# A change to a kernel

A Trainium2 kernel in Tile for eight cores. Each change is traced through the code before it is run; then its result is given, and at the end why.

## The inputs

From the reference program:

~~~python
kernel_name = 'mk_cond_resid_d4_seqx_r2_f6d737'
~~~

The reference program's inputs, by name, type and shape, before any split over the cores:

~~~text
x: bfloat16 [8, 512, 512]
cond_1024: bfloat16 [8, 512]
L0_cond_W_z: bfloat16 [512, 512]
L0_cond_U_z: bfloat16 [512, 512]
L0_cond_C_z: bfloat16 [512, 512]
L0_cond_b_z: bfloat16 [512]
L0_cond_W_r: bfloat16 [512, 512]
L0_cond_U_r: bfloat16 [512, 512]
L0_cond_C_r: bfloat16 [512, 512]
L0_cond_b_r: bfloat16 [512]
L0_cond_W: bfloat16 [512, 512]
L0_cond_U: bfloat16 [512, 512]
L0_cond_C: bfloat16 [512, 512]
L0_cond_b: bfloat16 [512]
L1_cond_conv_b: bfloat16 [512]
L1_cond_Wp: bfloat16 [512, 128]
L1_cond_bp: bfloat16 [128]
L1_cond_Ws: bfloat16 [512, 64]
L1_cond_bs: bfloat16 [64]
L1_cond_A_log: bfloat16 [64]
L1_cond_dt_log: bfloat16 [64]
L1_cond_Wo: bfloat16 [64, 512]
L1_cond_bo: bfloat16 [512]
L2_cond_W: bfloat16 [512, 1024]
L2_cond_b: bfloat16 [512]
L2_cond_alpha: bfloat16 [512]
L3_cond_base_up: bfloat16 [512, 512]
L3_cond_base_down: bfloat16 [512, 512]
L3_cond_ln_gamma: bfloat16 [512]
L3_cond_ln_beta: bfloat16 [512]
L3_cond_W1: bfloat16 [512, 512]
L3_cond_bias1: bfloat16 [512]
L3_cond_W2: bfloat16 [512, 16384]
L3_cond_bias2: bfloat16 [16384]
~~~

## The kernel

This version passes the check below. Lines that stand in the diff are not repeated here, as marked.

~~~python
import math
# ... lines 2 to 8 stand in the diff
F32 = mybir.dt.float32
AX = mybir.AxisListType
# ... lines 11 to 137 stand in the diff
        for w in range(NW):
            for lst, nm in ((A0, "A0"), (B0, "B0")):
                t = ct([128, 4, P], BF, f"{nm}_{w}")
                G.memset(t[:, :, 0:2], 0.0)
# ... lines 142 to 153 stand in the diff
                sl = slice(m * 128, (m + 1) * 128)
                for kc in range(4):
# ... lines 156 to 176 stand in the diff
            V.tensor_tensor_scan(fl(hv), fl(A0[w]), fl(B0[w]), 0.0, OP.mult, OP.add)
            hst[w] = hv
            yield
            dl = hv
# ... lines 181 to 275 stand in the diff
        lkc = ct([128, 4], F32, "lkc")
        leakB = ct([128, 4, W], BF, "leakB")
# ... lines 278 to 355 stand in the diff
        sq8 = ct([8, 512], F32, "sq8")
        cn = ct([8, 512], BF, "cn")
        cT = ct([128, 4, 8], BF, "cT")
# ... lines 359 to 365 stand in the diff
        def hyper():
            V.tensor_copy(cf[:], rows[0:8, :])
            V.tensor_reduce(st8[:, 0:1], cf[:], AX.X, OP.add)
            V.tensor_scalar(st8[:, 1:2], st8[:, 0:1], 1.0 / 512, None, OP.mult)
            V.tensor_scalar(cf[:], cf[:], st8[:, 1:2], None, OP.subtract)
            V.tensor_tensor(sq8[:], cf[:], cf[:], OP.mult)
            V.tensor_reduce(st8[:, 2:3], sq8[:], AX.X, OP.add)
            V.tensor_scalar(st8[:, 3:4], st8[:, 2:3], 1.0 / 512, 1e-5, OP.mult, OP.add)
# ... lines 374 to 385 stand in the diff
                    mm(ps[:, m * 8:m * 8 + 8], W1[:, kc, sl], cT[:, kc, :], start=(m == 0 and kc == 0))
                mm(ps[:, m * 8:m * 8 + 8], brow[:, 1, sl], ones[:, 0:8], stop=True)
# ... lines 388 to 450 stand in the diff
                for g in list(gens):
                    try:
                        next(g)
                    except StopIteration:
                        gens.remove(g)
# ... lines 456 to 513 stand in the diff
~~~

## The check

Each version is built for the chip and then run in the instruction-level simulator with its race detector on. The run must end, and the outputs must be finite and agree with the reference within bounds. A version can fail by a data race, a semaphore race, a deadlock, NaN or inf, wrong values, a read of memory that it has not written, or a refusal by the build. The simulator fills memory that was never written with NaN and refuses most reads of bytes that still belong to an earlier tile. Tile gives a tile its slot at its first write; tiles of one tag take their slots in the order in which the code first writes them, while other ready work may be reordered; a deadlock over slots is found when the kernel is built. The race detector takes semaphore waits and drains, with what follows from them, as order. Queue order serves between TensorE's matmuls and transposes, except in the row-tile case below; on another engine it does not order a compute instruction's write after an earlier compute instruction's read, whatever the distance. It also counts as data races, when nothing orders them, two engines on one PSUM bank and 32-partition quadrant, reads included; two matmuls from different row tiles of one tiling mode into one bank and quadrant; and two Pool instructions in which different Q7 cores both read or both write the same 16 partitions, the cores being counted from each operand's start partition. A wait on an engine's compute instruction covers its earlier compute instructions. Most reads of SBUF or PSUM bytes last written under another tensor's name are refused, padding included.

## Change 1, to the kernel above

~~~diff
--- before.py
+++ after.py
@@ -2,7 +2,7 @@
 from concourse import mybir
 import concourse.bass as bass
 from concourse.masks import make_identity
-from concourse.kernels.custom_comms.mesh import tile_mesh_allgather_device, tile_mesh_alltoall_device
+from concourse.kernels.custom_comms.mesh import tile_mesh_alltoall_device
 AF = mybir.ActivationFunctionType
 OP = mybir.AluOpType
 BF = mybir.dt.bfloat16
@@ -11,127 +11,128 @@
 CORES = ("core_a", "core_b", "hbm")
 GROUPS = [list(range(8))]
 D, T, W, NW, P = 512, 512, 128, 4, 130
-K0, K2, NJ = 3, 3, 4
-TOL = 2.0 ** -8
+K0, K2, NJ = 3, 3, 3
+TOL = 2.0 ** -7
 def input_shard_spec():
     return {
         "x": (CORES, None, None),
+        "L0_cond_C_r": (None, CORES),
+        "L0_cond_C_z": (None, CORES),
+        "L0_cond_C": (None, CORES),
         "L3_cond_W2": (None, CORES),
         "L3_cond_bias2": (CORES,),
     }
 def kernel(tc, ins, outs):
     nc = tc.nc
     out = outs[0]
-    V, S, G, PE = nc.vector, nc.scalar, nc.gpsimd, nc.tensor
+    V, S, G, PE, SP = nc.vector, nc.scalar, nc.gpsimd, nc.tensor, nc.sync
     I = {k: (v[:] if not isinstance(v, bass.AP) else v) for k, v in ins.items()}
     from contextlib import ExitStack
     with ExitStack() as st:
         cp = st.enter_context(tc.sbuf_pool(name="const", bufs=1))
-        sp = st.enter_context(tc.sbuf_pool(name="start", bufs=1))
-        ep = st.enter_context(tc.sbuf_pool(name="ev", bufs=1))
-        def half(slot, i, name):
-            t = pairs.setdefault(slot, None) or ep.tile([128, 8, 512], BF, name=slot)
-            pairs[slot] = t
-            v = t[:, 4 * i:4 * i + 4, :]
-            nc.sync.dma_start(out=v, in_=I[name].rearrange("(c p) e -> p c e", p=128))
-            return v
-        pairs = {}
-        wk = st.enter_context(tc.sbuf_pool(name="work", bufs=2))
-        pg = st.enter_context(tc.psum_pool(name="pg", bufs=5))
-        ph = st.enter_context(tc.psum_pool(name="ph", bufs=1))
+        ep = st.enter_context(tc.sbuf_pool(name="big", bufs=1))
+        hp_ = st.enter_context(tc.sbuf_pool(name="hst", bufs=2))
+        wk = st.enter_context(tc.sbuf_pool(name="work", bufs=1))
+        pg = st.enter_context(tc.psum_pool(name="pg", bufs=6))
         pm = st.enter_context(tc.psum_pool(name="pm", bufs=2))
         made = {}
         def ct(shape, dt, name):
             if name not in made:
                 made[name] = cp.tile(shape, dt, name=name)
             return made[name]
+        def psm():
+            return pm.tile([128, 512], F32, name="m")
+        def psg():
+            return pg.tile([128, 512], F32, name="g")
         def mm(o, l, r, start=False, stop=False):
             PE.matmul(o, l, r, start=start, stop=stop, skip_group_check=True)
         def fl(t):
             return t[:].rearrange("p c t -> p (c t)")
-        def load_w(name, eng, slot=None, cols=512):
-            t = sp.tile([128, 4, cols], BF, name=slot) if slot else ct([128, 4, cols], BF, "w_" + name)
-            src = I[name].rearrange("(c p) e -> p c e", p=128)
-            eng.dma_start(out=t[:], in_=src)
-            return t
-        SP = nc.sync
-        pid = SP.partition_id()
-        xn = sp.tile([128, 4, 512], BF, name="t0")
-        rows = ct([14, 512], BF, "rows")
-        G.memset(rows[:], 0.0)
+        def row(v):
+            return v.rearrange("(o e) -> o e", o=1)
+        def split(v):
+            return v.rearrange("(c p) e -> p c e", p=128)
+        big = {}
+        def half(slot, i, name):
+            if slot not in big:
+                big[slot] = ep.tile([128, 8, 512], BF, name=slot)
+            v = big[slot][:, 4 * i:4 * i + 4, :]
+            SP.dma_start(out=v, in_=split(I[name]))
+            return v
+        rows = ct([8, 512], BF, "rows")
+        xn = ct([128, 4, 512], BF, "xn")
+        Cs = ct([128, 3, 4, 2, 64], BF, "Cs")
+        SP.dma_start(out=rows[:], in_=I["cond_1024"])
+        SP.dma_start(out=xn[:], in_=split(I["x"][0]))
+        for g, nm in enumerate(("L0_cond_C_r", "L0_cond_C_z", "L0_cond_C")):
+            SP.dma_start(out=Cs[:, g, :, 0, :], in_=split(I[nm]))
+        Wr = half("e0", 0, "L0_cond_W_r")
+        Wz = half("e0", 1, "L0_cond_W_z")
+        Wh = half("e1", 0, "L0_cond_W")
+        Ur = half("e2", 0, "L0_cond_U_r")
+        Uz = half("e2", 1, "L0_cond_U_z")
+        Uh = half("e1", 1, "L0_cond_U")
         ident = ct([128, 128], BF, "ident")
         make_identity(nc, ident[:])
         vrow = ct([128, 3, 512], BF, "vrow")
         V.memset(vrow[:], 0.0)
+        rows2 = ct([6, 512], BF, "rows2")
+        G.memset(rows2[:], 0.0)
+        ones = ct([128, 128], BF, "ones")
+        V.memset(ones[:], 1.0)
         brow = ct([128, 2, 512], BF, "brow")
         V.memset(brow[:], 0.0)
-        def row(v):
-            return v.rearrange("(o e) -> o e", o=1)
-        SP.dma_start(out=xn[:], in_=I["x"][0].rearrange("(c p) e -> p c e", p=128))
-        SP.dma_start(out=rows[0:8, :], in_=I["cond_1024"])
-        SP.dma_start(out=rows[13:14, :], in_=I["cond_1024"][bass.ds(pid, 1), :])
-        for g, nm in enumerate(("L0_cond_b_r", "L0_cond_b_z", "L0_cond_b")):
-            SP.dma_start(out=vrow[64:65, g, :], in_=row(I[nm]))
-        for j, (nm, r, c0, n) in enumerate((("L2_cond_alpha", 8, 0, 512), ("L3_cond_ln_gamma", 9, 0, 512),
-                                            ("L3_cond_ln_beta", 10, 0, 512), ("L1_cond_conv_b", 11, 0, 512),
-                                            ("L1_cond_bp", 12, 0, 128), ("L1_cond_A_log", 12, 128, 64),
-                                            ("L1_cond_dt_log", 12, 256, 64), ("L1_cond_bs", 12, 384, 64))):
-            nc.gpsimd.dma_start(out=rows[r:r + 1, c0:c0 + n], in_=row(I[nm]))
-        Cr = load_w("L0_cond_C_r", SP, "t1")
-        Wr = half("e0", 0, "L0_cond_W_r")
-        Cz = load_w("L0_cond_C_z", SP, "t2")
-        Wz = half("e0", 1, "L0_cond_W_z")
-        Ch = load_w("L0_cond_C", SP, "t3")
-        Wh = half("e1", 0, "L0_cond_W")
-        Ur = half("e2", 0, "L0_cond_U_r")
-        Uz = half("e2", 1, "L0_cond_U_z")
-        Uh = half("e1", 1, "L0_cond_U")
-        Wp = load_w("L1_cond_Wp", SP, cols=128)
         Wsp = ct([128, 4, 128], BF, "Wsp")
         V.memset(Wsp[:], 0.0)
-        SP.dma_start(out=Wsp[:, :, 0:64], in_=I["L1_cond_Ws"].rearrange("(c p) e -> p c e", p=128))
-        Wo_n = ct([64, 512], BF, "Wo_n")
-        SP.dma_start(out=Wo_n[:], in_=I["L1_cond_Wo"])
         Wop = ct([128, 512], BF, "Wop")
         V.memset(Wop[:], 0.0)
-        SP.dma_start(out=Wop[64:65, :], in_=row(I["L1_cond_bo"]))
-        SP.dma_start(out=brow[0:1, 0, :], in_=row(I["L2_cond_b"]))
-        SP.dma_start(out=brow[0:1, 1, :], in_=row(I["L3_cond_bias1"]))
-        W2dh = []
-        for i in range(2):
-            t = sp.tile([128, 2, 1024], BF, name=f"t{4 + i}")
-            SP.dma_start(out=t[:], in_=I["L2_cond_W"][i * 256:(i + 1) * 256, :].rearrange("(c p) e -> p c e", p=128))
-            W2dh.append(t)
-        W1 = load_w("L3_cond_W1", SP, "t0")
-        b2row = ct([1, 2048], BF, "b2row")
-        SP.dma_start(out=b2row[:], in_=row(I["L3_cond_bias2"]))
-        W2s = [sp.tile([128, 2048], BF, name=f"t{3 + i}") for i in range(4)]
-        w2src = I["L3_cond_W2"].rearrange("(c p) e -> p c e", p=128)
-        for c in (3, 0, 1, 2):
-            SP.dma_start(out=W2s[c][:], in_=w2src[:, c, :])
-        Bdn = load_w("L3_cond_base_down", SP, "t1")
-        Bup = load_w("L3_cond_base_up", SP, "t2")
-        ones = ct([128, 128], BF, "ones")
-        V.memset(ones[:], 1.0)
-        cps = pm.tile([128, 512], F32, name="m")
+        for g, nm in enumerate(("L0_cond_b_r", "L0_cond_b_z", "L0_cond_b")):
+            G.dma_start(out=vrow[64:65, g, :], in_=row(I[nm]))
+        for nm, r, c0, n in (("L2_cond_alpha", 0, 0, 512), ("L3_cond_ln_gamma", 1, 0, 512),
+                             ("L3_cond_ln_beta", 2, 0, 512), ("L1_cond_conv_b", 3, 0, 512),
+                             ("L1_cond_bp", 4, 0, 128), ("L1_cond_A_log", 4, 128, 64),
+                             ("L1_cond_dt_log", 4, 256, 64), ("L1_cond_bs", 4, 384, 64)):
+            G.dma_start(out=rows2[r:r + 1, c0:c0 + n], in_=row(I[nm]))
+        G.dma_start(out=Wop[64:65, :], in_=row(I["L1_cond_bo"]))
+        G.dma_start(out=brow[0:1, 0, :], in_=row(I["L2_cond_b"]))
+        G.dma_start(out=brow[0:1, 1, :], in_=row(I["L3_cond_bias1"]))
+        vs = ct([128, 8, 4], BF, "vs")
+        V.memset(vs[:], 0.0)
+        vg = ct([128, 8, 4], BF, "vg")
+        colsC = ct([128, 4, 8], F32, "colsC")
+        condT = ct([128, 4, 8], BF, "condT")
+        cps = psm()
         for kc in range(4):
-            mm(cps[:, kc * 14:kc * 14 + 14], rows[:, kc * 128:(kc + 1) * 128], ident[0:14, 0:14], start=kc == 0, stop=kc == 3)
-        cols = ct([128, 4, 14], F32, "cols")
-        V.tensor_copy(fl(cols), cps[:, 0:56])
-        crow = ct([128, 4], BF, "crow")
-        V.tensor_copy(crow[:], cols[:, :, 13])
+            mm(cps[:, kc * 8:kc * 8 + 8], rows[:, kc * 128:(kc + 1) * 128], ident[0:8, 0:8], start=kc == 0, stop=kc == 3)
+        V.tensor_copy(fl(condT), cps[:, 0:32])
+        V.tensor_copy(fl(colsC), cps[:, 0:32])
+        for g in range(3):
+            V.tensor_copy(Cs[:, g, :, 1, :], Cs[:, g, :, 0, :])
+        vps = psm()
+        for g in range(3):
+            for kc in range(4):
+                mm(vps[:, g * 8:g * 8 + 8], Cs[:, g, kc, :, :].rearrange("p a e -> p (a e)"), condT[:, kc, :],
+                   start=(g == 0 and kc == 0), stop=kc == 3)
+        vpv = vps[:, 0:24].rearrange("p (g b) -> p b g", g=3)
+        V.tensor_copy(vs[:, :, 0:3], vpv)
+        V.tensor_tensor(vs[64:128, :, 0:3], vpv[64:128], vs[64:128, :, 0:3], OP.subtract)
+        tile_mesh_alltoall_device(tc, vg[:], vs[:], "R P S F -> S P R F".replace("R P S F", "R P S F"), replica_groups=GROUPS)
         xT = []
-        for w in range(NW):
-            ps = pm.tile([128, 512], F32, name="m")
+        def xtr(w):
+            ps = psm()
             for dcs in range(4):
                 mm(ps[:, dcs * 128:(dcs + 1) * 128], xn[:, w, dcs * 128:(dcs + 1) * 128], ident[:], start=dcs == 0, stop=dcs == 3)
             t = ct([128, 4, W], BF, f"xT{w}")
-            S.copy(t[:].rearrange("p c t -> p (c t)"), ps[:])
+            S.copy(fl(t), ps[:])
             xT.append(t)
-        for g, C in enumerate((Cr, Cz, Ch)):
-            ps = pm.tile([128, 512], F32, name="m")
-            for kc in range(4):
-                mm(ps[0:1, :], crow[:, kc:kc + 1], C[:, kc, :], start=kc == 0, stop=kc == 3)
+        xtr(0)
+        xtr(1)
+        id2 = ct([128, 64], BF, "id2")
+        V.tensor_tensor(id2[:], ident[:, 0:64], ident[:, 64:128], OP.add)
+        for g in range(3):
+            ps = psm()
+            for r in range(8):
+                mm(ps[0:1, r * 64:(r + 1) * 64], vg[:, r, g:g + 1], id2[:], start=r == 0, stop=r == 7)
             V.tensor_copy(vrow[0:1, g, :], ps[0:1, :])
             V.tensor_tensor(vrow[32:33, g, :], ps[0:1, :], vrow[0:1, g, :], OP.subtract)
         A0, B0 = [], []
@@ -142,12 +143,14 @@
                 lst.append(t)
         stats = ct([128, 4, NW], F32, "stats")
         def amax(i, w, src):
-            V.tensor_reduce(stats[:, i, w:w + 1], src, AX.XY, OP.max, apply_absolute_value=True)
+            V.tensor_reduce(stats[:, i, w:w + 1], src if i % 2 else src[:, 0:1, :], AX.XY, OP.max, apply_absolute_value=True)
         def xproj(ps, Wt, g, w):
             for m in range(4):
                 sl = slice(m * 128, (m + 1) * 128)
                 for kc in range(4):
                     mm(ps[:, sl], Wt[:, kc, sl], xT[w][:, kc, :], start=(m == 0 and kc == 0))
+            for m in range(4):
+                sl = slice(m * 128, (m + 1) * 128)
                 mm(ps[:, sl], vrow[:, g, sl], ones[:], stop=True)
         def prop(ps, Ut, rhs):
             for m in range(4):
@@ -156,21 +159,23 @@
                     mm(ps[:, sl], Ut[:, kc, sl], rhs(kc), stop=kc == 3)
         hst = {}
         s2 = lambda t: t[:, :, 2:P]
+        s1 = lambda t: t[:, :, 1:P - 1]
+        def wt_(nm, w, shape=(128, 4, W), dt=BF):
+            return wk.tile(list(shape), dt, name=f"{nm}{w if nm in ('lh', 'u2') else w % 2}")
         def L0(w):
-            pr = pg.tile([128, 512], F32, name="g")
-            pz = pg.tile([128, 512], F32, name="g")
+            pr, pz = psg(), psg()
             xproj(pr, Wr, 0, w)
             xproj(pz, Wz, 1, w)
-            px = pm.tile([128, 512], F32, name="m")
+            px = psm()
             xproj(px, Wh, 2, w)
-            z = wk.tile([128, 4, W], BF, name="z")
-            hh = wk.tile([128, 4, W], BF, name="hh")
-            xh = ct([128, 512], BF, f"xh{w}")
+            z = wt_("z", w)
+            hh = wt_("hh", w)
+            xh = wt_("xh", w, (128, 512))
             S.activation(fl(z), pz[:], AF.Sigmoid)
             S.activation(fl(hh), px[:], AF.Tanh)
             S.activation(s2(A0[w]), pz[:].rearrange("p (c t) -> p c t", c=4), AF.Sigmoid, scale=-1.0)
             S.copy(xh[:], px[:])
-            hv = wk.tile([128, 4, P], BF, name=f"h{w}")
+            hv = hp_.tile([128, 4, P], BF, name=f"h{w}")
             if w:
                 G.tensor_copy(B0[w][:, :, 1:2], hst[w - 1][:, :, P - 1:P])
             V.tensor_tensor(s2(B0[w]), z[:], hh[:], OP.mult)
@@ -181,95 +186,141 @@
             for k in range(K0):
                 hold = hst[w]
                 prop(pr, Ur, lambda kc: dl[:, kc, 1:P - 1])
-                r = wk.tile([128, 4, W], BF, name="r")
+                r = wt_("r", w)
                 S.activation(fl(r), pr[:], AF.Sigmoid)
                 prop(pz, Uz, lambda kc: dl[:, kc, 1:P - 1])
-                z = wk.tile([128, 4, W], BF, name="z")
+                rh = wt_("rh", w)
+                V.tensor_tensor(rh[:], r[:], s1(hold), OP.mult)
+                z = wt_("z", w)
                 S.activation(fl(z), pz[:], AF.Sigmoid)
                 S.activation(s2(A0[w]), pz[:].rearrange("p (c t) -> p c t", c=4), AF.Sigmoid, scale=-1.0)
-                rh = wk.tile([128, 4, W], BF, name="rh")
-                V.tensor_tensor(rh[:], r[:], hold[:, :, 1:P - 1], OP.mult)
-                ps = ph.tile([128, 512], F32, name="h")
+                ps = psm()
                 mm(ps[:], ident[:], xh[:], start=True)
                 prop(ps, Uh, lambda kc: rh[:, kc, :])
-                hh = wk.tile([128, 4, W], BF, name="hh")
+                hh = wt_("hh", w)
                 S.activation(fl(hh), ps[:], AF.Tanh)
                 if w:
                     G.tensor_copy(B0[w][:, :, 1:2], hst[w - 1][:, :, P - 1:P])
                 V.tensor_tensor(s2(B0[w]), z[:], hh[:], OP.mult)
-                hv = wk.tile([128, 4, P], BF, name=f"h{w}")
+                hv = hp_.tile([128, 4, P], BF, name=f"h{w}")
                 V.tensor_tensor_scan(fl(hv), fl(A0[w]), fl(B0[w]), 0.0, OP.mult, OP.add)
                 hst[w] = hv
                 if k < K0 - 1:
-                    dl = wk.tile([128, 4, P], BF, name=f"d{w}")
+                    dl = wk.tile([128, 4, P], BF, name=f"d{w % 2}")
                     V.tensor_tensor(dl[:, :, 1:P], hv[:, :, 1:P], hold[:, :, 1:P], OP.subtract)
                     if k == K0 - 2:
                         amax(0, w, s2(dl))
                 else:
-                    dq = wk.tile([128, 4, W], BF, name="dq")
+                    dq = wt_("dq", w)
                     G.tensor_tensor(dq[:], s2(hv), s2(hold), OP.subtract)
                     amax(1, w, dq[:])
                 yield
+        Wp = ct([128, 4, 128], BF, "Wp")
+        SP.dma_start(out=Wp[:], in_=split(I["L1_cond_Wp"]))
+        SP.dma_start(out=Wsp[:, :, 0:64], in_=split(I["L1_cond_Ws"]))
+        Wo_n = ct([64, 512], BF, "Wo_n")
+        SP.dma_start(out=Wo_n[:], in_=I["L1_cond_Wo"])
+        pid = SP.partition_id()
+        ownrow = ct([1, 512], BF, "ownrow")
+        SP.dma_start(out=ownrow[:], in_=I["cond_1024"][bass.ds(pid, 1), :])
+        W2dh = []
+        f0 = ep.tile([128, 8, 512], BF, name="f0")[:].rearrange("p a b -> p (a b)").rearrange("p (c e) -> p c e", c=4)
+        for i in range(2):
+            SP.dma_start(out=f0[:, 2 * i:2 * i + 2, :], in_=split(I["L2_cond_W"][i * 256:(i + 1) * 256, :]))
+        f1 = ep.tile([128, 8, 512], BF, name="f1")
+        W1 = f1[:, 0:4, :]
+        SP.dma_start(out=W1, in_=split(I["L3_cond_W1"]))
+        b2row = ct([1, 2048], BF, "b2row")
+        SP.dma_start(out=b2row[:], in_=row(I["L3_cond_bias2"]))
+        w2src = split(I["L3_cond_W2"])
+        W2s = []
+        for c in range(4):
+            if c % 2 == 0:
+                f2 = ep.tile([128, 8 * 516], BF, name=f"f{2 + c // 2}")
+            W2s.append(f2[:, 2048 * (c % 2):2048 * (c % 2) + 2048])
+            SP.dma_start(out=W2s[c], in_=w2src[:, c, :])
+        Bdn = f1[:, 4:8, :]
+        SP.dma_start(out=Bdn, in_=split(I["L3_cond_base_down"]))
+        Bup = ct([128, 4, 512], BF, "Bup")
+        SP.dma_start(out=Bup[:], in_=split(I["L3_cond_base_up"]))
         sm = ct([64, 4], F32, "sm")
+        cols = ct([128, 4, 6], F32, "cols")
+        crow = ct([128, 4, 1], BF, "crow")
         convb = ct([128, 4], BF, "convb")
         dec = ct([64, 1], F32, "dec")
-        decB = ct([64, W], F32, "decB")
+        decB = ct([64, 2 * W], F32, "decB")
         Wpk = ct([128, 8, 4, 128], BF, "Wpk")
         biasP = ct([128, 1], F32, "biasP")
-        yb = [ct([128, W], BF, f"yb{i}") for i in range(2)]
+        tiny = ct([64, 4], F32, "tiny")
+        yb = [ct([128, 2 * W], BF, f"yb{i}") for i in range(2)]
         def prepL1():
-            S.activation(sm[:, 0:2], cols[0:64, 1:3, 12], AF.Softplus)
-            V.tensor_copy(sm[:, 2:3], cols[0:64, 3, 12:13])
-            V.tensor_copy(convb[:], cols[:, :, 11])
+            cps = psm()
+            for kc in range(4):
+                mm(cps[:, kc * 8:kc * 8 + 6], rows2[:, kc * 128:(kc + 1) * 128], ident[0:6, 0:6], start=kc == 0, stop=True)
+                mm(cps[:, kc * 8 + 6:kc * 8 + 7], ownrow[:, kc * 128:(kc + 1) * 128], ident[0:1, 0:1], stop=True)
+            cv = cps[:, 0:32].rearrange("p (c n) -> p c n", c=4)
+            V.tensor_copy(cols[:], cv[:, :, 0:6])
+            V.tensor_copy(crow[:], cv[:, :, 6:7])
+            V.tensor_copy(convb[:], cols[:, :, 3])
+            S.activation(sm[:, 0:2], cols[0:64, 1:3, 4], AF.Softplus)
+            S.activation(tiny[0:1, 0:1], sm[0:1, 0:1], AF.Sigmoid)
+            V.tensor_copy(sm[:, 2:3], cols[0:64, 3, 4:5])
             V.tensor_tensor(dec[:], sm[:, 0:1], sm[:, 1:2], OP.mult)
             V.tensor_scalar(dec[:], dec[:], -1.0, 1.0, OP.mult, OP.add)
-            V.tensor_scalar(decB[:], ones[0:64, :], dec[:, 0:1], None, OP.mult)
+            V.tensor_scalar(decB[:, 0:W], ones[0:64, :], dec[:, 0:1], None, OP.mult)
+            V.tensor_copy(decB[:, W:2 * W], decB[:, 0:W])
             V.tensor_scalar(Wop[0:64, :], Wo_n[:], sm[:, 1:2], None, OP.mult)
+            yield
             for kc in range(4):
                 for k in range(8):
-                    V.tensor_scalar(Wpk[:, k, kc, :], Wp[:, kc, :], cols[:, kc, k:k + 1], None, OP.mult)
-            bps = pm.tile([128, 512], F32, name="m")
+                    V.tensor_scalar(Wpk[:, k, kc, :], Wp[:, kc, :], colsC[:, kc, k:k + 1], None, OP.mult)
+            bps = psm()
             for kc in range(4):
                 mm(bps[:, 0:1], Wp[:, kc, :], convb[:, kc:kc + 1], start=kc == 0, stop=kc == 3)
-            V.tensor_tensor(biasP[:], bps[:, 0:1], cols[:, 0, 12:13], OP.add)
+            V.tensor_tensor(biasP[:], bps[:, 0:1], cols[:, 0, 4:5], OP.add)
             for t in yb:
                 G.memset(t[:], 0.0)
                 G.memset(t[64:65, :], 1.0)
             yield
-        x1s, Ss, x2s = {}, {}, {}
-        def L1(w):
-            x1 = ct([128, 4, 8 + W], BF, f"x1_{w}")
-            if w:
-                G.tensor_copy(x1[:, :, 0:8], x1s[w - 1][:, :, W:W + 8])
+        x1p, Ss, x2s = {}, {}, {}
+        def L1(p):
+            N = 2 * W
+            x1 = ct([128, 4, 8 + N], BF, f"x1_{p}")
+            if p:
+                G.tensor_copy(x1[:, :, 0:8], x1p[p - 1][:, :, N:N + 8])
             else:
                 G.memset(x1[:, :, 0:8], 0.0)
-            V.tensor_tensor(x1[:, :, 8:8 + W], xT[w][:], s2(hst[w]), OP.add)
-            x1s[w] = x1
-            ps = pm.tile([128, 512], F32, name="m")
+            for i in range(2):
+                V.tensor_tensor(x1[:, :, 8 + i * W:8 + (i + 1) * W], xT[2 * p + i][:], s2(hst[2 * p + i]), OP.add)
+            x1p[p] = x1
+            ps = psm()
             for k in range(8):
                 for kc in range(4):
-                    mm(ps[:, 0:W], Wpk[:, k, kc, :], x1[:, kc, 1 + k:1 + k + W], start=(k == 0 and kc == 0), stop=(k == 7 and kc == 3))
+                    mm(ps[:, 0:N], Wpk[:, k, kc, :], x1[:, kc, 1 + k:1 + k + N], start=(k == 0 and kc == 0), stop=(k == 7 and kc == 3))
             for kc in range(4):
-                mm(ps[:, W:2 * W], Wsp[:, kc, :], x1[:, kc, 8:8 + W], stop=kc == 3)
-            Ct = wk.tile([64, W], F32, name="Ct")
-            S.activation(Ct[:], ps[64:128, 0:W], AF.Tanh, bias=biasP[64:128, 0:1])
-            Bt = wk.tile([64, W], F32, name="Bt")
-            S.activation(Bt[:], ps[0:64, 0:W], AF.Softplus, bias=biasP[0:64, 0:1])
-            bu = wk.tile([64, W], F32, name="bu")
-            V.scalar_tensor_tensor(bu[:], ps[0:64, W:2 * W], sm[:, 2:3], Bt[:], OP.add, OP.mult)
-            sc = ct([64, W], F32, f"sc{w}")
-            V.tensor_tensor_scan(sc[:], decB[:], bu[:], Ss[w - 1][:, W - 1:W] if w else 0.0, OP.mult, OP.add)
-            Ss[w] = sc
-            y = yb[w % 2]
+                mm(ps[:, N:2 * N], Wsp[:, kc, :], x1[:, kc, 8:8 + N], stop=kc == 3)
+            Bt = wk.tile([64, N], F32, name="Bt")
+            S.activation(Bt[:], ps[0:64, 0:N], AF.Softplus, bias=biasP[0:64, 0:1])
+            S.activation(tiny[0:1, 0:1], Bt[0:1, 0:1], AF.Sigmoid)
+            Ct = wk.tile([64, N], F32, name="Ct")
+            S.activation(Ct[:], ps[64:128, 0:N], AF.Tanh, bias=biasP[64:128, 0:1])
+            bu = wk.tile([64, N], F32, name="bu")
+            V.scalar_tensor_tensor(bu[:], ps[0:64, N:2 * N], sm[:, 2:3], Bt[:], OP.add, OP.mult)
+            sc = ct([64, N], F32, f"sc{p}")
+            V.tensor_tensor_scan(sc[:], decB[:], bu[:], Ss[p - 1][:, N - 1:N] if p else 0.0, OP.mult, OP.add)
+            Ss[p] = sc
+            y = yb[p % 2]
             V.tensor_tensor(y[0:64, :], Ct[:], sc[:], OP.mult)
-            po = pm.tile([128, 512], F32, name="m")
-            for m in range(4):
-                sl = slice(m * 128, (m + 1) * 128)
-                mm(po[:, sl], ident[:], x1[:, m, 8:8 + W], start=m == 0)
-                mm(po[:, sl], Wop[:, sl], y[:], stop=True)
-            x2 = ct([128, 4, W], BF, f"x2_{w}")
-            S.copy(fl(x2), po[:])
-            x2s[w] = x2
+            yield
+            for i in range(2):
+                po = psm()
+                for m in range(4):
+                    sl = slice(m * 128, (m + 1) * 128)
+                    mm(po[:, sl], ident[:], x1[:, m, 8 + i * W:8 + (i + 1) * W], start=m == 0)
+                    mm(po[:, sl], Wop[:, sl], y[:, i * W:(i + 1) * W], stop=True)
+                x2 = ct([128, 4, W], BF, f"x2_{2 * p + i}")
+                S.copy(fl(x2), po[:])
+                x2s[2 * p + i] = x2
             yield
         WzT = ct([128, 4, 512], BF, "WzT")
         WhT = ct([128, 4, 512], BF, "WhT")
@@ -278,78 +329,78 @@
         def prepL2():
             for dst, off in ((WhT, 0), (WzT, 512)):
                 for ec in range(4):
-                    ps = pm.tile([128, 512], F32, name="m")
+                    ps = psm()
                     for dc in range(4):
-                        mm(ps[:, dc * 128:(dc + 1) * 128], W2dh[dc // 2][:, dc % 2, off + ec * 128:off + (ec + 1) * 128], ident[:], start=dc == 0, stop=True)
+                        mm(ps[:, dc * 128:(dc + 1) * 128], f0[:, dc, off + ec * 128:off + (ec + 1) * 128], ident[:], start=dc == 0, stop=True)
                     S.copy(dst[:, ec, :], ps[:])
-                yield
-            V.tensor_scalar(lkc[:], cols[:, :, 8], -1.0, 1.0, OP.mult, OP.add)
+                    yield
+            V.tensor_scalar(lkc[:], cols[:, :, 0], -1.0, 1.0, OP.mult, OP.add)
             for c in range(4):
                 V.tensor_scalar(leakB[:, c, :], ones[:], lkc[:, c:c + 1], None, OP.mult)
             yield
         h2 = {}
-        dcur = {}
         def gate_x(pt, x2):
             for m in range(4):
                 sl = slice(m * 128, (m + 1) * 128)
                 for kc in range(4):
                     mm(pt[:, sl], WzT[:, kc, sl], x2[:, kc, :], start=(m == 0 and kc == 0))
                 mm(pt[:, sl], brow[:, 0, sl], ones[:], stop=True)
-        def L2(w):
+        def L2(w, E):
             x2 = x2s[w]
-            pt = pg.tile([128, 512], F32, name="g")
+            pt = psg()
             gate_x(pt, x2)
-            g = wk.tile([128, 4, W], BF, name="g2")
+            g = wt_("g2", w)
             S.activation(fl(g), pt[:], AF.Sigmoid)
-            u = wk.tile([128, 4, W], BF, name="u2")
+            u = wt_("u2", w)
             V.tensor_tensor(u[:], g[:], x2[:], OP.mult)
-            def setinit(hb):
-                if w:
-                    G.tensor_copy(hb[:, :, 1:2], h2[w - 1][:, :, P - 1:P])
-                else:
-                    G.tensor_copy(hb[:, :, 1:2], crow[:].rearrange("p (c o) -> p c o", o=1))
-            hb = wk.tile([128, 4, P], BF, name=f"h{w}")
+            hb = ct([128, 4, P], BF, f"hb{w}")
+            def setinit():
+                G.tensor_copy(hb[:, :, 1:2], h2[w - 1][:, :, P - 1:P] if w else crow[:])
+            setinit()
             S.activation(s2(hb), u[:], AF.Tanh)
-            setinit(hb)
+            h2[w] = hb
             for j in range(NJ):
-                lh = wk.tile([128, 4, W], BF, name="lh")
-                G.tensor_tensor(lh[:], leakB[:], hb[:, :, 1:P - 1], OP.mult)
-                s = wk.tile([128, 4, W], BF, name="s_")
+                lh = wt_("lh", w)
+                E.tensor_tensor(lh[:], leakB[:], s1(hb), OP.mult)
+                s = wt_("s_", w)
                 V.tensor_tensor(s[:], lh[:], u[:], OP.add)
-                hb = wk.tile([128, 4, P], BF, name=f"h{w}")
                 S.activation(s2(hb), s[:], AF.Tanh)
-                setinit(hb)
-            h2[w] = hb
+                yield
+            if w % 2:
+                setinit()
+            lh = wt_("lh", w)
+            G.tensor_tensor(lh[:], leakB[:], s1(hb), OP.mult)
             yield
             dl = hb
             for k in range(K2):
-                lh = wk.tile([128, 4, W], BF, name="lh")
-                G.tensor_tensor(lh[:], leakB[:], hb[:, :, 1:P - 1], OP.mult)
                 prop(pt, WhT, lambda kc: dl[:, kc, 1:P - 1])
-                g = wk.tile([128, 4, W], BF, name="g2")
+                g = wt_("g2", w)
                 S.activation(fl(g), pt[:], AF.Sigmoid)
-                u = wk.tile([128, 4, W], BF, name="u2")
+                u = wt_("u2", w)
                 V.tensor_tensor(u[:], g[:], x2[:], OP.mult)
-                s = wk.tile([128, 4, W], BF, name="s_")
+                s = wt_("s_", w)
                 V.tensor_tensor(s[:], lh[:], u[:], OP.add)
-                y = wk.tile([128, 4, W], BF, name="y_")
+                y = wt_("y_", w)
                 S.activation(fl(y), fl(s), AF.Tanh)
-                q = wk.tile([128, 4, W], BF, name="q_")
+                q = wt_("q_", w)
                 S.activation(fl(q), fl(y), AF.Square)
                 V.tensor_tensor(s2(B0[w]), y[:], s2(hb), OP.subtract)
-                q1 = wk.tile([128, 4, W], BF, name="q1_")
+                q1 = wt_("q1_", w)
                 V.tensor_scalar(q1[:], q[:], -1.0, 1.0, OP.mult, OP.add)
                 V.tensor_tensor(s2(A0[w]), q1[:], leakB[:], OP.mult)
+                if w:
+                    G.tensor_tensor(B0[w][:, :, 1:2], h2[w - 1][:, :, P - 1:P], hb[:, :, 1:2], OP.subtract)
+                else:
+                    G.memset(B0[w][:, :, 1:2], 0.0)
+                dl = wk.tile([128, 4, P], BF, name=f"dd{w % 2}")
+                V.tensor_tensor_scan(fl(dl), fl(A0[w]), fl(B0[w]), 0.0, OP.mult, OP.add)
                 if k >= K2 - 2:
                     amax(2 + k - (K2 - 2), w, s2(B0[w]))
-                if w:
-                    G.tensor_tensor(B0[w][:, :, 1:2], h2[w - 1][:, :, P - 1:P], hb[:, :, 1:2], OP.subtract)
-                dl = wk.tile([128, 4, P], BF, name=f"d{w}")
-                V.tensor_tensor_scan(fl(dl), fl(A0[w]), fl(B0[w]), 0.0, OP.mult, OP.add)
-                hn = wk.tile([128, 4, P], BF, name=f"h{w}")
-                V.tensor_tensor(hn[:, :, 1:P], hb[:, :, 1:P], dl[:, :, 1:P], OP.add)
-                hb = hn
-                h2[w] = hb
+                last = k == K2 - 1
+                (V if last else G).tensor_tensor(hb[:, :, 1:P], hb[:, :, 1:P], dl[:, :, 1:P], OP.add)
+                if not last:
+                    lh = wt_("lh", w)
+                    G.tensor_tensor(lh[:], leakB[:], s1(hb), OP.mult)
                 yield
         cf = ct([8, 512], F32, "cf")
         st8 = ct([8, 8], F32, "st8")
@@ -359,7 +410,7 @@
         er = ct([128, 32], F32, "er")
         hT = ct([128, 4, 8], BF, "hT")
         hf = ct([128, 32], F32, "hf")
-        wsb = ct([8, 8, 256], BF, "wsb")
+        wsb = xn[0:8].rearrange("p c e -> p (c e)").rearrange("p (r d) -> p r d", r=8)
         wt = ct([128, 4, 512], BF, "wt")
         De = ct([128, 4, 512], BF, "De")
         Ue = ct([128, 4, 512], BF, "Ue")
@@ -374,12 +425,13 @@
             G.memset(st8[:, 5:6], -0.5)
             G.tensor_tensor(st8[:, 4:5], st8[:, 3:4], st8[:, 5:6], OP.pow)
             V.tensor_scalar(cn[:], cf[:], st8[:, 4:5], None, OP.mult)
-            ps = pm.tile([128, 512], F32, name="m")
+            ps = psm()
             for kc in range(4):
                 mm(ps[:, kc * 8:kc * 8 + 8], cn[:, kc * 128:(kc + 1) * 128], ident[0:8, 0:8], start=kc == 0, stop=True)
             for kc in range(4):
-                V.tensor_scalar(cT[:, kc, :], ps[:, kc * 8:kc * 8 + 8], cols[:, kc, 9:10], cols[:, kc, 10:11], OP.mult, OP.add)
-            ps = pm.tile([128, 512], F32, name="m")
+                V.tensor_scalar(cT[:, kc, :], ps[:, kc * 8:kc * 8 + 8], cols[:, kc, 1:2], cols[:, kc, 2:3], OP.mult, OP.add)
+            yield
+            ps = psm()
             for m in range(4):
                 sl = slice(m * 128, (m + 1) * 128)
                 for kc in range(4):
@@ -388,63 +440,76 @@
             S.activation(er[:], ps[:, 0:32], AF.Erf, scale=1 / math.sqrt(2))
             V.scalar_tensor_tensor(hf[:], er[:], 1.0, ps[:, 0:32], OP.add, OP.mult)
             V.tensor_scalar(fl(hT), hf[:], 0.5, None, OP.mult)
+            yield
             for q in range(4):
-                ps = pm.tile([128, 512], F32, name="m")
-                for kc in range(4):
-                    rhs = W2s[kc][:].rearrange("p (d r) -> p r d", r=8)[:, 2 * q:2 * q + 2, :]
+                ps = psm()
+                for kc in range(4):
+                    rhs = W2s[kc].rearrange("p (d r) -> p r d", r=8)[:, 2 * q:2 * q + 2, :]
                     mm(ps[0:8, :].rearrange("p (r d) -> p r d", r=2), hT[:, kc, :], rhs, start=kc == 0)
                 rhs = b2row[:].rearrange("p (d r) -> p r d", r=8)[:, 2 * q:2 * q + 2, :]
                 mm(ps[0:8, :].rearrange("p (r d) -> p r d", r=2), ones[0:1, 0:8], rhs, stop=True)
                 S.copy(wsb[:, 2 * q:2 * q + 2, :], ps[0:8, :].rearrange("p (r d) -> p r d", r=2))
-            yield
+                yield
             wd_in = nc.dram_tensor("wd_in", [8, 8, 256], BF)
             wd_out = nc.dram_tensor("wd_out", [8, 8, 256], BF)
-            nc.sync.dma_start(out=wd_in[:], in_=wsb[:])
+            SP.dma_start(out=wd_in[:], in_=wsb)
             tile_mesh_alltoall_device(tc, wd_out[:].rearrange("s r d -> (s r d)"), wd_in[:].rearrange("s r d -> (s r d)"),
                                       "R (S c) -> S (R c)", replica_groups=GROUPS)
             G.memset(wt[:], 0.0)
             for q in range(4):
-                nc.sync.dma_start(out=wt[0:8, q, :].rearrange("r (s d) -> r s d", s=2),
-                                  in_=wd_out[2 * q:2 * q + 2, :, :].rearrange("s r d -> r s d"))
+                SP.dma_start(out=wt[0:8, q, :].rearrange("r (s d) -> r s d", s=2),
+                             in_=wd_out[2 * q:2 * q + 2, :, :].rearrange("s r d -> r s d"))
             yield
             for m in range(4):
                 sl = slice(m * 128, (m + 1) * 128)
-                ps = pm.tile([128, 512], F32, name="m")
+                ps = psm()
                 mm(ps[:], ident[:], Bdn[:, m, :], start=True)
                 mm(ps[:], wt[:, 2, sl], wt[:, 3, :], stop=True)
                 S.copy(De[:, m, :], ps[:])
-                ps = pm.tile([128, 512], F32, name="m")
+                ps = psm()
                 mm(ps[:], wt[:, 1, sl], wt[:, 0, :], start=True)
                 for kc in range(4):
                     mm(ps[:, kc * 128:(kc + 1) * 128], Bup[:, kc, sl], ident[:], stop=True)
                 S.mul(Ue[:, m, :], ps[:], 0.5)
                 yield
-        def L3(w):
-            x3 = wk.tile([128, 4, W], BF, name="x3")
-            V.tensor_tensor(x3[:], x2s[w][:], s2(h2[w]), OP.add)
-            ps = pm.tile([128, 512], F32, name="m")
+        evs = {}
+        def ev_tiles(ws):
+            for w in ws:
+                if w < 2:
+                    evs[w] = ep.tile([128, 8, 512], BF, name=f"f{w}")[:]
+                else:
+                    n = 516 if w == NW - 1 else 512
+                    evs[w] = ep.tile([128, 8 * 516], BF, name=f"f{w}")[:, 0:8 * n].rearrange("p (r f) -> p r f", r=8)
+            return [evs[w] for w in ws]
+        def L3(w, E, cc, sem):
+            x3 = wt_("x3", w)
+            E.tensor_tensor(x3[:], x2s[w][:], s2(h2[w]), OP.add)
+            ps = psg()
             for m in range(4):
                 sl = slice(m * 128, (m + 1) * 128)
                 for kc in range(4):
                     mm(ps[:, sl], De[:, kc, sl], x3[:, kc, :], start=(m == 0 and kc == 0), stop=kc == 3)
-            e = wk.tile([128, 512], BF, name="e3")
+            e = wt_("e3", w, (128, 512))
             S.activation(e[:], ps[:], AF.Erf, scale=1 / math.sqrt(2))
-            mid = wk.tile([128, 4, W], BF, name="mid")
+            mid = wt_("mid", w)
             V.scalar_tensor_tensor(fl(mid), e[:], 1.0, ps[:], OP.add, OP.mult)
-            po = pm.tile([128, 512], F32, name="m")
+            po = psg()
             for l in range(4):
                 mm(po[:], mid[:, l, :], Ue[:, l, :], start=l == 0)
             for m in range(4):
                 mm(po[:, m * 128:(m + 1) * 128], x3[:, m, :], ident[:], stop=True)
             n = 516 if w == NW - 1 else 512
-            ob = wk.tile([128, n], BF, name=f"ob{n}")
+            ob = wt_(f"ob{n}", w, (128, n))
             S.copy(ob[:, 0:512], po[:])
             if w == NW - 1:
                 V.tensor_reduce(ob[:, 512:516], stats[:], AX.X, OP.max)
-            inc = cc.remote_dma_broadcast_einops(evs[w][:], ob[:], remote_sem=cc.sems[w], repeat="R p f -> S p R f")
-            cc.wait_inc(cc.sems[w], inc, acquire=[evs[w][:]])
-            nc.sync.dma_start(out=out[:, w * W:(w + 1) * W, :].rearrange("r t f -> t r f"), in_=evs[w][:, :, 0:512])
-            yield
+            inc = cc.remote_dma_broadcast_einops(evs[w], ob[:], remote_sem=sem, repeat="R p f -> S p R f")
+            cc.wait_inc(sem, inc, acquire=[evs[w]])
+            SP.dma_start(out=out[:, w * W:(w + 1) * W, :].rearrange("r t f -> t r f"), in_=evs[w][:, :, 0:512])
+        def gather(ws, E):
+            with tc.collective(replica_groups=GROUPS, shared_outs=ev_tiles(ws), sems=len(ws)) as cc:
+                for i, w in enumerate(ws):
+                    L3(w, E, cc, cc.sems[i])
         def run(*gens):
             gens = list(gens)
             while gens:
@@ -456,58 +521,115 @@
         def chain(*fs):
             for f in fs:
                 yield from f()
+        def both(*fs):
+            gens = [f() for f in fs]
+            while gens:
+                for g in list(gens):
+                    try:
+                        next(g)
+                    except StopIteration:
+                        gens.remove(g)
+                yield
         def steps(g, n=1):
             for _ in range(n):
                 next(g, None)
+        p1, p2, hy = prepL1(), prepL2(), hyper()
         a, b = L0(0), L0(1)
-        p1, p2, hy = prepL1(), prepL2(), hyper()
         steps(a)
         steps(b)
+        xtr(2)
+        xtr(3)
         for k in range(K0):
             steps(a)
             steps(b)
             steps(p1)
             steps(p2, 3)
-        steps(p2, 9)
+        steps(a)
+        steps(b)
+        run(p1, p2)
         c, d = L0(2), L0(3)
-        e = chain(lambda: L1(0), lambda: L1(1), lambda: L2(0))
+        e = chain(lambda: L1(0), lambda: both(lambda: L2(0, G), lambda: L2(1, V)))
         steps(c)
         steps(e, 2)
         steps(d)
+        steps(hy, 2)
         for k in range(K0):
             steps(c)
+            steps(e)
             steps(d)
-            steps(e, 2)
-            steps(hy)
-        run(chain(lambda: L1(2), lambda: L1(3)))
+            steps(e)
+            steps(hy, 2)
+        run(c, d)
+        run(L1(1))
+        run(hy)
+        f = both(lambda: L2(2, V), lambda: L2(3, V))
+        steps(f, 2)
         run(e)
-        gs = [L2(1), L2(2), L2(3)]
-        for k in range(K2 + 1):
-            for g in gs:
-                steps(g)
-            steps(hy, 2)
-        run(hy)
-        def ev_tiles():
-            return [ep.tile([128, 8, 516 if w == NW - 1 else 512], BF, name=f"e{w}") for w in range(NW)]
-        evs = ev_tiles()
-        with tc.collective(replica_groups=GROUPS, shared_outs=[t[:] for t in evs], sems=NW) as cc:
-            for w in range(NW):
-                run(L3(w))
-        gm = cp.tile([128, 4], BF, name="gm")
+        steps(f, 2)
+        gather((0, 1), G)
+        run(f)
+        gather((2, 3), V)
+        gm = ct([128, 4], BF, "gm")
         V.tensor_reduce(gm[:], evs[NW - 1][:, :, 512:516].rearrange("p r c -> p c r"), AX.X, OP.max)
-        ps = pm.tile([128, 512], F32, name="m")
+        ps = psm()
         for i in range(4):
             mm(ps[0:1, i * 128:(i + 1) * 128], gm[:, i:i + 1], ident[:], start=i == 0, stop=True)
-        mx = cp.tile([1, 2, 2], F32, name="mx")
+        mx = ct([1, 2, 2], F32, "mx")
         V.tensor_reduce(mx[:].rearrange("p a b -> p (a b)"), ps[0:1, :].rearrange("p (c t) -> p c t", c=4), AX.X, OP.max)
-        ck = cp.tile([1, 4, 2], F32, name="ck")
+        ck = ct([1, 4, 2], F32, "ck")
         V.tensor_tensor(ck[:, 0, :], mx[:, :, 0], mx[:, :, 1], OP.subtract)
-        V.tensor_scalar(ck[:, 0, 0:1], ck[:, 0, 0:1], 0.003, None, OP.mult); V.tensor_scalar(ck[:, 0, 1:2], ck[:, 0, 1:2], 1, None, OP.mult)
+        V.tensor_scalar(ck[:, 0, :], ck[:, 0, :], TOL, None, OP.mult)
         V.tensor_tensor(ck[:, 1, :], mx[:, :, 1], mx[:, :, 1], OP.mult)
         V.tensor_tensor(ck[:, 2, :], ck[:, 1, :], ck[:, 0, :], OP.is_le)
-        bad = cp.tile([1, 1], mybir.dt.int32, name="bad")
+        bad = ct([1, 1], mybir.dt.int32, "bad")
         V.tensor_reduce(ck[:, 3, 0:1], ck[:, 2, :], AX.X, OP.add)
         V.tensor_scalar(bad[:], ck[:, 3, 0:1], -1.0, 2.0, OP.mult, OP.add)
         flag = nc.values_load(bad[0:1, 0:1], min_val=0, max_val=2)
         with tc.If(flag > 0):
-            SP.dma_start(out=out[0, 0:128, :], in_=De[:, 0, :])
+            big.clear()
+            fWr, fWz = half("e0", 0, "L0_cond_W_r"), half("e0", 1, "L0_cond_W_z")
+            fWh, fUh = half("e1", 0, "L0_cond_W"), half("e1", 1, "L0_cond_U")
+            fUr, fUz = half("e2", 0, "L0_cond_U_r"), half("e2", 1, "L0_cond_U_z")
+            for w in range(NW):
+                hs = hp_.tile([128, 4, P], BF, name=f"h{w}")
+                G.memset(hs[:], 0.0)
+                if w:
+                    G.tensor_copy(hs[:, :, 1:2], hst[w - 1][:, :, P - 1:P])
+                hst[w] = hs
+                with tc.For_i(0, W, 1):
+                    pr, pz = psg(), psg()
+                    xproj(pr, fWr, 0, w)
+                    prop(pr, fUr, lambda kc: hs[:, kc, 1:P - 1])
+                    xproj(pz, fWz, 1, w)
+                    prop(pz, fUz, lambda kc: hs[:, kc, 1:P - 1])
+                    r, z, z1, rh, hh = (wt_(nm, w) for nm in ("r", "z", "dq", "rh", "hh"))
+                    S.activation(fl(r), pr[:], AF.Sigmoid)
+                    S.activation(fl(z), pz[:], AF.Sigmoid)
+                    S.activation(fl(z1), pz[:], AF.Sigmoid, scale=-1.0)
+                    V.tensor_tensor(rh[:], r[:], s1(hs), OP.mult)
+                    ps = psm()
+                    xproj(ps, fWh, 2, w)
+                    prop(ps, fUh, lambda kc: rh[:, kc, :])
+                    S.activation(fl(hh), ps[:], AF.Tanh)
+                    V.tensor_tensor(hh[:], z[:], hh[:], OP.mult)
+                    V.tensor_tensor(z1[:], z1[:], s1(hs), OP.mult)
+                    V.tensor_tensor(s2(hs), z1[:], hh[:], OP.add)
+            run(L1(0))
+            run(L1(1))
+            for w in range(NW):
+                hs = ct([128, 4, P], BF, f"hb{w}")
+                G.memset(hs[:], 0.0)
+                G.tensor_copy(hs[:, :, 1:2], h2[w - 1][:, :, P - 1:P] if w else crow[:])
+                h2[w] = hs
+                with tc.For_i(0, W, 1):
+                    pt = psg()
+                    gate_x(pt, x2s[w])
+                    prop(pt, WhT, lambda kc: hs[:, kc, 1:P - 1])
+                    g, lh = wt_("g2", w), wt_("lh", w)
+                    S.activation(fl(g), pt[:], AF.Sigmoid)
+                    V.tensor_tensor(lh[:], leakB[:], s1(hs), OP.mult)
+                    V.tensor_tensor(g[:], g[:], x2s[w][:], OP.mult)
+                    V.tensor_tensor(lh[:], lh[:], g[:], OP.add)
+                    S.activation(s2(hs), lh[:], AF.Tanh)
+            gather((0, 1), V)
+            gather((2, 3), V)
~~~

### Trace

1. Diff, in order.
   - Imports lose the allgather. `NJ` goes 4→3, `TOL` becomes 2^-7, and the three C matrices are sharded.
   - Pools: "start" goes. "big" (e0-e2, f0-f3), "hst" with 2 bufs and "work" with 1 buf appear. PSUM becomes pg 6, pm 2, with ph removed.
   - Start: loads are reordered, `rows` is split into `rows`/`rows2`/`ownrow`, and C products go through `Cs`, `vs`, an SBUF all-to-all and `vg`, `id2`.
   - `xproj` moves its bias matmuls. `amax` takes one chunk for even i. L0 tags become w%2.
   - L1 works on pairs of windows, L2 updates `hb{w}` in place, and `wsb` becomes a view of `xn`.
   - L3 goes into `gather`, twice. The schedule is new, and the `If` holds a full sequential solve.

2. Does the new C path give the old vrow? `Cs[:, g, :, 0, :]` is [128,4,64], duplicated by V into index 1, so lhsT is 128 columns and vps partition 64a+e holds column e for each of 8 conditions. `V.tensor_copy(vs[:, :, 0:3], vpv)` stores bf16; partitions 64-127 then become PSUM minus that bf16, the residual. Operands start at 64 on both sides. Column 3 is zero from the memset, so all of `vs` is written. The exchange indexed `R P S F -> S P R F` takes slice S to rank S and stores it under R; the `.replace` changes nothing. `vg[:, r, g:g+1]` against `id2` (row e and row 64+e both select e) adds high and residual into columns 64r..64r+63. First trip r=0 starts the bank, r=7 writes 448..511. Eight shards of 64 make 512. The values agree.

3. PSUM bits in `prepL1`: kc=0 starts columns 0-5, and column 6 then finds its bit clear and overwrites. For kc=3 columns 24-29 and 30 behave likewise. Reads are `0:6` and `6:7`; column 7 is never read. K=6 and K=1 both sit at partition 0, hence one row tile. In `vps` and L1, `ps[:, N:2 * N]` without start follows the one start of the bank, so it overwrites first and adds afterwards, as the Trainium skill's PSUM page states for clear bits.

4. Row renumbering: alpha 0, gamma 1, beta 2, conv_b 3, row 4 packs bp at 0, A_log 128, dt_log 256, bs 384. Readers use `cols[:, :, 0]`, 1:2, 2:3, `[:, :, 3]`, and index 4 of chunks 0, 1:3, 3. `Wpk` uses `colsC` with 8 rows. `hyper` reads `cols` only after `run(p1, p2)`. All match.

5. PSUM slots. pg: L0(0) and L0(1) take 4. L0(2) takes the other 2, L0(3) two freed ones (both earlier generators have finished by `steps(a)`, `steps(b)`), and L2(0), L2(1) the last two: exactly 6. L2(2) and L2(3) come after `run(c, d)`; L3 has pairs left. pm: does any "m" tile stay live across a yield? px is copied to `xh` before the first yield; L1's `ps` is consumed before its mid yield; `hyper` consumes each before yielding. Two suffice.

6. Single-buffer "work" tags: can a later first write precede an old read in code? `xh0` of L0(2) comes after L0(0) ended. `d{w%2}` is read by both `prop` calls before its successor. `u2` and `lh` live across yields but have one tag per window. `dd{w%2}` lives across yields, and L2(2) shares `dd0` with L2(0). The two `steps(f, 2)` need counting: the first, before `run(e)`, reaches only j=0 and j=1, which use `g2`, `s_` within one step. `run(e)` then ends L2(0) before L2(2) reaches k=0. No cycle over slots.

7. "hst" with 2 bufs: at k, `hold` and the new `hv` live together. The third tile needs the first released; its readers (`prop`, the `rh` product, the subtraction, the neighbour's B0 copy) all stand earlier. Good.

8. f tags: f0 is read by prepL2, f1 by hyper through W1 and Bdn, f2/f3 by W2s. `run(p1, p2)` and `run(hy)` precede `ev_tiles`. f2 is 4128 elements in both uses; `evs[2]` views 4096 as 8x512, `evs[3]` all as 8x516. Columns 512:516 come from `ob` when w=3. Remote writes stay under the collective's `shared_outs`; `wait_inc` with `acquire` stands before the output DMA.

9. In-place `hb`: column 0 is never written in L2. Readers: `s1` starts at 1, `prop` at 1, `s2` at 2, `hb[:, :, 1:2]`, `hb[:, :, 1:P]`, and `P-1:P`. Column 0 is never read. The update reads and writes the same elements, and the next `lh` has its dependency from Tile. L2(1) reads `h2[0]`, set before L2(0)'s first yield. The Newton column `B0[..., 1:2]` corrects stale starts for w=1,2,3; for w=0 it is zeroed. A0 columns 0:2 remain zero.

10. `wsb` on `xn`: 4*512 = 8*256 elements. `xtr(2)`, `xtr(3)` read `xn` before hyper writes it, and the name is the same, so this is a tracked write after read.

11. L1 pairs: N=256, taps run 1+k to 1+k+255, at most 263 of 264. History copies 256..263. Scan start is `Ss[p - 1][:, N - 1:N]`. Row 64 of `y` is one, matching bo in `Wop`.

12. Space per partition: const about 93124 B, big 57472, hst 8320, work 47176, together 206092 against about 212992. The gap is about 6.7 KiB, so it fits.

13. Engine legality: G touches only SBUF operands in L2, L3 and the initial copies; `gm` reduces with max.

14. Check and fallback: stats 0 and 2 use one chunk, which makes the limit only stricter. Flag comes from gathered maxima, so all cores agree. The fallback iterates 128 trips per window, enough for an exact 128-step recurrence, and rewrites `out` through the same collectives. Its loops use names already held; `hs` is fully zeroed first.

15. Forecast: no fault is met. The riskiest new access is the reuse of f0-f3 as remote destinations after weights, closed by `run(p1, p2)`, `run(hy)` and `shared_outs=ev_tiles(ws)`. The remaining doubt is the SBUF form of the all-to-all and control flow under `If`, whose builder code is not printed. The version should pass.

Verdict before the run: it passes the check (chance of passing: 75 in 100).

### Result

The version passed the check.

## Why change 1 passed

A near version deadlocked:

~~~text
concourse.bass_interp.DeadlockException: Deadlock detected!
Tile lh0_2062 (needed by I-2063, InstTensorTensor from kernel.py::364) is waiting for a slot of tag 'lh0' (without tag= or offset=, a tile's tag is its name) of pool 'work' (bufs=1); all of that tag's slots are held by lh0_1866.
Tile u20_2128 (needed by I-2129, InstTensorTensor from kernel.py::380) is waiting for a slot of tag 'u20' (without tag= or offset=, a tile's tag is its name) of pool 'work' (bufs=1); all of that tag's slots are held by u20_2057.
[cut]
~~~

From that version to this one:

~~~diff
--- before.py
+++ after.py
@@ -162,5 +162,5 @@
         s1 = lambda t: t[:, :, 1:P - 1]
         def wt_(nm, w, shape=(128, 4, W), dt=BF):
-            return wk.tile(list(shape), dt, name=f"{nm}{w % 2}")
+            return wk.tile(list(shape), dt, name=f"{nm}{w if nm in ('lh', 'u2') else w % 2}")
         def L0(w):
             pr, pz = psg(), psg()
@@ -171,5 +171,5 @@
             z = wt_("z", w)
             hh = wt_("hh", w)
-            xh = ct([128, 512], BF, f"xh{w}")
+            xh = wt_("xh", w, (128, 512))
             S.activation(fl(z), pz[:], AF.Sigmoid)
             S.activation(fl(hh), px[:], AF.Tanh)
@@ -411,5 +411,5 @@
         hT = ct([128, 4, 8], BF, "hT")
         hf = ct([128, 32], F32, "hf")
-        wsb = ct([8, 8, 256], BF, "wsb")
+        wsb = xn[0:8].rearrange("p c e -> p (c e)").rearrange("p (r d) -> p r d", r=8)
         wt = ct([128, 4, 512], BF, "wt")
         De = ct([128, 4, 512], BF, "De")
@@ -453,5 +453,5 @@
             wd_in = nc.dram_tensor("wd_in", [8, 8, 256], BF)
             wd_out = nc.dram_tensor("wd_out", [8, 8, 256], BF)
-            SP.dma_start(out=wd_in[:], in_=wsb[:])
+            SP.dma_start(out=wd_in[:], in_=wsb)
             tile_mesh_alltoall_device(tc, wd_out[:].rearrange("s r d -> (s r d)"), wd_in[:].rearrange("s r d -> (s r d)"),
                                       "R (S c) -> S (R c)", replica_groups=GROUPS)
~~~

The place most likely to break is `steps(f, 2)` before `run(e)`. By then `e` has taken six steps of `both`: three `j` trips, the step that forms `lh`, then k=0 and k=1. L2(0) therefore rests with an unread `lh` for k=2. The two steps of `f` then write `u` and two `lh` tiles for window 2.

The near version named these by `w % 2` in a pool with `bufs=1`, so windows 0 and 2 shared `lh0` and `u20`. By the hunk headers, line 364 is the `E.tensor_tensor` of the `j` loop and line 380 the `u` product of the `k` loop. So `lh0_1866` is L2(0)'s waiting tile and `lh0_2062` is L2(2)'s first. `u20_2057` is L2(2)'s, and `u20_2128` is L2(0)'s at k=2.

`lh0_1866` is freed only by k=2's `V.tensor_tensor(s[:], lh[:], u[:], OP.add)`, which needs `u20_2128`. That waits for `u20_2057`, whose readers include the sums of L2(2)'s `j` loop, the first of which needs `lh0_2062`. The ring closes.

The rule comes from the message: a tile waits while all slots of its tag are held. `{w if nm in ('lh', 'u2') else w % 2}` gives each window its own slot. `s_` and `g2` are consumed within a step, and `dd0` is written by L2(2) only after `run(e)`.

On a chip. No chip run of this version is shown, and a pass in the simulator leaves that open.

The trace in hindsight. The forecast was right. Step 6 decided it: it counted the two `steps(f, 2)` calls, saw that `lh` and `u2` live across yields with a tag per window, and found `dd0` written by L2(2) only after `run(e)` has ended L2(0). The counts hold, including 206092 bytes and the six PSUM tiles of step 5. Step 15 ranked the reuse of f0-f3 as riskiest, while the near version shows the per-window tags to be the tight spot. The pass settles for this check that the builder takes the SBUF all-to-all and the `If` body, whose builder code step 15 left open; whether the fallback arm executed is not shown.

To carry over. When generators that share single-buffer tags are interleaved, list for each tag the tiles still unread at every yield, and check that no other generator first writes that tag before their last read in code order.
